# A change to a kernel

A Trainium2 kernel in Tile for eight cores. Each change is traced through the code before it is run; then its result is given, and at the end why.

## The inputs

From the reference program:

~~~python
kernel_name = 'mk_cond_resid_d4_seqx_r2_3bbf1d'
~~~

The reference program's inputs, by name, type and shape, before any split over the cores:

~~~text
x: bfloat16 [128, 128, 2048]
cond_128: bfloat16 [128, 128]
fside_S_0: bfloat16 [128]
L0_cond_weight: bfloat16 [128, 32, 9]
L0_cond_c_weight: bfloat16 [128, 128]
L1_cond_W0: bfloat16 [128, 128]
L1_cond_b0: bfloat16 [128]
L1_cond_W1: bfloat16 [128, 128]
L1_cond_b1: bfloat16 [128]
L1_cond_W2: bfloat16 [128, 8]
L1_cond_b2: bfloat16 [8]
L1_cond_weight: bfloat16 [8, 128, 128, 1]
L1_cond_bias_k: bfloat16 [8, 128]
L2_cond_weight: bfloat16 [128, 32, 9]
L2_cond_c_weight: bfloat16 [128, 128]
L3_cond_W0: bfloat16 [128, 128]
L3_cond_b0: bfloat16 [128]
L3_cond_W1: bfloat16 [128, 128]
L3_cond_b1: bfloat16 [128]
L3_cond_W2: bfloat16 [128, 8]
L3_cond_b2: bfloat16 [8]
L3_cond_weight: bfloat16 [8, 128, 128, 1]
L3_cond_bias_k: bfloat16 [8, 128]
~~~

## The kernel

This version passes the check below.

~~~python
from contextlib import ExitStack
import ml_dtypes
import numpy as np
import concourse.bass as bass
import concourse.tile as tile
from concourse import mybir
from concourse.kernels.custom_comms.operand import get_peer_info
from concourse.libnrt import PhysicalAddress, logical_to_physical_core_id
BF = mybir.dt.bfloat16
F32 = mybir.dt.float32
ACT = mybir.ActivationFunctionType
ALU = mybir.AluOpType
AX = mybir.AxisListType
ENG = mybir.EngineType
R = 8
W = R - 1
ARRIVAL = (0, 1, 3, 4, 2, 5, 6)
C = 128
L = 2048
T = 9
H = 4
SEG = 512
ALL_STEPS = 3
STEPS = 18
TWICE = ALL_STEPS + W * STEPS - 128
SPARE = W - 2
NRX = 4
NX = 3
HALVES = (((0, 1024), (1024, 1024)), ((0, 1020), (1020, 1028)))
def input_shard_spec():
    return {}
def _constants():
    p = np.arange(128)[:, None]
    q = np.arange(128)[None, :]
    cols = [p == q, p % 32 == q % 32, p % 64 == q % 64, p // 64 == np.arange(2), p // 32 % 2 == np.arange(2), p // 32 == np.arange(4)]
    return np.concatenate([c.astype(np.float32) for c in cols], axis=1).astype(ml_dtypes.bfloat16)
def _core(rank_logical):
    return PhysicalAddress.from_phys(logical_to_physical_core_id(rank_logical))
def kernel(tc, ins, outs):
    with ExitStack() as es:
        es.enter_context(tc.manual_schedule(engines={ENG.PE, ENG.Activation, ENG.DVE, ENG.SP, ENG.Pool}))
        _kernel(tc, es, ins, outs)
def _kernel(tc, es, ins, outs):
    nc = tc.nc
    out = outs[0]
    x = ins["x"]
    groups = [list(range(R))]
    const = es.enter_context(tc.sbuf_pool(name="const", bufs=1))
    work = es.enter_context(tc.sbuf_pool(name="work", bufs=2))
    zpool = es.enter_context(tc.sbuf_pool(name="z", bufs=3))
    psum = es.enter_context(tc.psum_pool(name="psum", bufs=1))
    def load_wk(eng, j):
        t = const.tile([128, 8, 128], BF, name=f"wk{j}")
        eng.dma_start(out=t[:], in_=ins[f"{layer[j]}_cond_weight"].rearrange("k o i a -> o k (i a)"))
        return t
    layer = ("L1", "L3")
    convs = ("L0", "L2")
    pid = nc.sync.partition_id()
    first = nc.s_assert_within(
        STEPS * pid - (STEPS - ALL_STEPS) * ((pid + W) // R) - TWICE * (pid // W), 0, 128 - STEPS,
        skip_runtime_bounds_check_because="partition_id is in range(8)",
    )
    rx = [const.tile([128, W, L], BF, name=f"rx{i}") for i in range(NRX)]
    xt = [const.tile([128, L + 2 * H], BF, name=f"x{i}") for i in range(NX)]
    x2t = [const.tile([128, L + 2 * H], BF, name=f"xm{i}") for i in range(2)]
    def bank(which, k):
        return psum.tile([128, 512], F32, name=f"ps{which}{k}")
    def banks(which):
        return [bank(which, k) for k in range(4)]
    def load(eng, name, shape, src):
        t = const.tile(shape, BF, name=name)
        eng.dma_start(out=t[:], in_=src)
        return t
    def load_x(s):
        def go():
            nc.sync.dma_start(
                out=xt[s % NX][:, H:H + L],
                in_=x[bass.ds(first + s, 1)].rearrange("b p l -> p (b l)"),
            )
        if s < ALL_STEPS:
            go()
        else:
            with tc.If(pid != 0):
                go()
    def sends(s):
        return [k for k in ARRIVAL if k != SPARE or s < STEPS - TWICE]
    def row(v):
        return v.rearrange("(a n) -> a n", a=1)
    wl, cw, mlp = [None] * 2, [None] * 2, {}
    def load_wl(eng, j):
        wl[j] = load(eng, f"wl{j}", [32, 4, 32 * T], ins[f"{convs[j]}_cond_weight"].rearrange("(g o) i t -> o g (i t)", g=4))
    def load_cw(eng, j):
        cw[j] = load(eng, f"cw{j}", [128, 128], ins[f"{convs[j]}_cond_c_weight"][:, :])
    def load_w(eng, nm, j):
        v = ins[f"{layer[j]}_cond_{nm}"]
        mlp[nm, j] = load(eng, f"{nm}_{j}", list(v.shape), v[:, :])
    def load_b(eng, nm, j):
        v = ins[f"{layer[j]}_cond_{nm}"]
        mlp[nm, j] = load(eng, f"{nm}_{j}", [1, v.shape[0]], row(v))
    for nm in ("b0", "b1", "b2"):
        for j in range(2):
            load_b(nc.gpsimd, nm, j)
    fs = load(nc.gpsimd, "fs", [128, 1], ins["fside_S_0"].rearrange("(n a) -> n a", a=1))
    for j in range(2):
        load_w(nc.gpsimd, "bias_k", j)
    cst = load(nc.scalar, "cst", [128, 392], nc.inline_tensor(_constants(), name="own_consts")[:, :])
    ident = cst[:, 0:128]
    rep = cst[:, 128:256]
    rep64 = cst[:, 256:384]
    pair = cst[:, 384:386]
    quad = cst[:, 388:392]
    load_wl(nc.scalar, 0)
    load_w(nc.scalar, "W0", 0)
    load_w(nc.scalar, "W1", 0)
    load_w(nc.scalar, "W1", 1)
    cond = const.tile([STEPS, C], BF, name="cond")
    nc.sync.dma_start(out=cond[:], in_=ins["cond_128"][bass.ds(first, STEPS), :])
    load_w(nc.sync, "W0", 1)
    xs = x[bass.ds(first, 1)]
    nc.sync.dma_start(out=xt[0][:, H:H + 1040], in_=xs[:, :, 0:1040].rearrange("b p l -> p (b l)"))
    load_w(nc.sync, "W2", 0)
    load_w(nc.sync, "W2", 1)
    load_cw(nc.sync, 0)
    tiny = const.tile([1, STEPS], BF, name="tiny")
    warm = const.tile([128, 512], BF, name="warm")
    ones = const.tile([1, STEPS], BF, name="ones")
    nc.vector.memset(ones[:], 1.0)
    nc.vector.memset(warm[:], 0.0)
    nc.scalar.activation(tiny[:], ones[:], ACT.Gelu)
    wk = [load_wk(nc.scalar, 0)]
    load_wl(nc.sync, 1)
    load_cw(nc.sync, 1)
    wk.append(load_wk(nc.sync, 1))
    nc.sync.dma_start(out=xt[0][:, H + 1040:H + L], in_=xs[:, :, 1040:L].rearrange("b p l -> p (b l)"))
    load_x(1)
    for t in (*xt, *x2t):
        nc.vector.memset(t[:, 0:H], 0.0)
        nc.vector.memset(t[:, H + L:], 0.0)
    load_x(2)
    gm = const.tile([128, 2], F32, name="gm")
    nc.vector.tensor_copy(gm[:], cst[:, 386:388])
    diag = const.tile([128, 4, 128], BF, name="diag")
    nc.vector.memset(diag[:], 0.0)
    for g in range(4):
        nc.vector.tensor_copy(diag[:, g, 32 * g:32 * g + 32], rep[:, 32 * g:32 * g + 32])
    wc = [const.tile([128, T, 64], BF, name=f"wc{j}") for j in range(2)]
    cwr = [const.tile([128, 2, 2, 64], BF, name=f"cwr{j}") for j in range(2)]
    cbias = [const.tile([128, 2, STEPS], F32, name=f"cb{j}") for j in range(2)]
    wt = [const.tile([128, 2, 512], BF, name=f"wt{j}") for j in range(2)]
    wcn = [const.tile([128, T, 32], BF, name=f"wcn{j}") for j in range(2)]
    cwn = [const.tile([128, 4, 4, 32], BF, name=f"cwn{j}") for j in range(2)]
    cbn = [const.tile([128, 4, STEPS], F32, name=f"cbn{j}") for j in range(2)]
    cT = const.tile([128, STEPS], BF, name="cT")
    arep = const.tile([STEPS, 16, 32], BF, name="arep")
    abc = const.tile([128, 4, STEPS], F32, name="abc")
    aT = const.tile([8, 2, STEPS], BF, name="aT")
    mbias = const.tile([128, 2, STEPS], F32, name="mbias")
    mm = nc.tensor.matmul
    def conv_weights(j, ps):
        v = wl[j][:].rearrange("o g (i t) -> o g i t", t=T)
        for t in range(T):
            o = ps[:, 32 * t:32 * t + 32]
            mm(o, v[:, :, :, t], ident[0:32, 0:32], start=True, stop=t != H)
            if t == H:
                mm(o, rep[0:32, :], ident[0:32, 0:32], start=False, stop=True)
    def conv_weights_out(j, ps):
        v = ps.rearrange("p (t o) -> p t o", t=T)
        nc.vector.tensor_scalar(wc[j][:, :, 0:32], v, gm[:, 0:1], None, ALU.mult)
        nc.scalar.activation(wc[j][:, :, 32:64], v, ACT.Identity, scale=gm[:, 1:2])
    def ctx_weights(j, ps):
        mm(ps, cw[j][:], ident, start=True, stop=True)
    def ctx_weights_out(j, ps):
        if j:
            narrow = const.tile([128, 128], BF, name="narrow")
            nc.scalar.copy(narrow[:], ps)
            ps = narrow[:]
        dup = ps.rearrange("p (r o) -> p r o", r=2).unsqueeze(2).to_broadcast([128, 2, 2, 64])
        (nc.gpsimd if j else nc.vector).tensor_copy(cwr[j][:], dup)
    def conv_bias(j, ps):
        for r in range(2):
            mm(ps[:, STEPS * r:STEPS * (r + 1)], cwr[j][:, r].rearrange("p c o -> p (c o)"), cT[:], start=True, stop=True)
    def conv_bias_out(j, ps):
        nc.vector.tensor_tensor(cbias[j][:], ps.rearrange("p (r s) -> p r s", r=2), side[:].unsqueeze(2).to_broadcast([128, 2, STEPS]), ALU.add)
    def narrow_weights(j):
        nc.gpsimd.tensor_tensor(wcn[j][:], wc[j][:, :, 0:32], wc[j][:, :, 32:64], ALU.add)
        v = cwr[j][:, :, 0].rearrange("p r (g o) -> p r g o", g=2)
        for r in range(2):
            nc.gpsimd.tensor_copy(cwn[j][:, 2 * r:2 * r + 2], v[:, r].unsqueeze(2).to_broadcast([128, 2, 4, 32]))
    def narrow_bias(j, ps):
        for g in range(4):
            mm(ps[:, STEPS * g:STEPS * (g + 1)], cwn[j][:, g].rearrange("p c o -> p (c o)"), cT[:], start=True, stop=True)
    def narrow_bias_out(j, ps):
        nc.vector.tensor_tensor(cbn[j][:], ps.rearrange("p (g s) -> p g s", g=4), siden[:].unsqueeze(2).to_broadcast([128, 4, STEPS]), ALU.add)
    def mix_weights(j, ps):
        flat = diag[:].rearrange("p g o -> p (g o)")
        for h in range(2):
            if h:
                mm(ps[h][:], ident, flat, start=True, stop=False)
            for g in range(4):
                for q in range(4):
                    mm(ps[h][32 * q:32 * q + 32, 128 * g:128 * g + 128], wk[j][:, 4 * h + q, 32 * g:32 * g + 32], ident,
                       start=not h, stop=not h or g == 3, tile_position=(0, 32 * q))
        nc.vector.tensor_tensor(wt[j][:, 0], ps[0][:], flat, ALU.add)
        nc.scalar.copy(wt[j][:, 1], ps[1][:])
    acc, y, m, x2 = {}, {}, {}, {}
    def span(j, half):
        return (0, L) if half is None else HALVES[j][half]
    def strips(j, half):
        n = span(j, half)[1]
        k = -(-n // (2 * SEG))
        return k, n // (2 * k)
    def taps(s, j, w, lo=0, hi=T, half=None):
        k, n = strips(j, half)
        if lo == 0:
            acc[s, j, half] = banks(w)[0:2 * k]
        src = x2[s] if j else xt[s % NX]
        ps = acc[s, j, half]
        at = span(j, half)[0]
        for t in range(lo, hi):
            if half is None:
                for g in range(4):
                    for c in range(4):
                        mm(
                            ps[g][32 * c:32 * c + 32, :],
                            wcn[j][32 * g:32 * g + 32, t],
                            src[32 * g:32 * g + 32, SEG * c + t:SEG * c + t + SEG],
                            start=t == 0, stop=t == T - 1, tile_position=(32 * g, 32 * c),
                        )
                continue
            for b in range(k):
                for r in range(2):
                    for c in range(2):
                        col = at + n * (2 * b + c) + t
                        mm(
                            ps[k * r + b][64 * c:64 * c + 64, 0:n],
                            wc[j][64 * r:64 * r + 64, t],
                            src[64 * r:64 * r + 64, col:col + n],
                            start=t == 0, stop=t == T - 1, tile_position=(64 * r, 64 * c),
                        )
    def conv_out(s, j, half=None):
        k, n = strips(j, half)
        y[s, j, half] = work.tile([128, 4, SEG], BF, name=f"y{j}")
        for g, ps in enumerate(acc.pop((s, j, half))):
            b = cbn[j][:, g, s:s + 1] if half is None else cbias[j][:, g // k, s:s + 1]
            o = y[s, j, half][:, g, 0:n]
            if g % 2:
                nc.scalar.activation(o, ps[:, 0:n], ACT.Identity, bias=b)
            else:
                nc.vector.tensor_scalar_add(o, ps[:, 0:n], b)
    def select(s, j, wide=False):
        n = 32 if wide else 128
        sel = work.tile([128, 2, n], BF, name=f"sel{n}{j}")
        for h in range(2):
            nc.vector.tensor_scalar(sel[:, h], rep[:, 0:n], abc[:, 2 * j + h, s:s + 1], None, ALU.mult)
        return sel
    def aggregate(s, j, ps, sel=None, wide=False, dve=False):
        sel = sel or select(s, j, wide)
        n = 2 if wide else 4
        ps = ps[:, 0:128 * n]
        for h in range(2):
            if wide:
                v = wt[j][:, h].rearrange("p (r g o) -> p r g o", r=2, g=2)
                for q in range(4):
                    mm(ps[32 * q:32 * q + 32, :], sel[:, h], v[:, :, q % 2], start=h == 0, stop=h == 1, tile_position=(0, 32 * q))
            else:
                mm(ps, sel[:, h], wt[j][:, h], start=h == 0, stop=h == 1)
        m[s, j] = mt = work.tile([128, n, 128], BF, name=f"m{n}{j}")
        mt = mt[:].rearrange("p r o -> p (r o)")
        if dve:
            nc.vector.tensor_copy(mt, ps)
        else:
            nc.scalar.copy(mt, ps)
    def conv(s, j, w, agg=True):
        taps(s, j, w, 0, 6)
        if agg:
            aggregate(s, j, bank(w ^ 1, 0)[:])
        taps(s, j, w, 6, T)
        conv_out(s, j)
        if j == 0 and s + NX < STEPS:
            load_x(s + NX)
    def mix(s, j, w, half=None, parts=1):
        at = span(j, half)[0]
        k, n = strips(j, half)
        if j:
            if half != 1 or parts == 2:
                outz[s] = zpool.tile([128, L], BF, name="z")
            dst = outz[s]
        else:
            x2[s] = x2t[s % 2]
            dst = x2[s][:, H:H + L]
        yy, mt = y.pop((s, j, half)), m[s, j]
        ps = banks(w)[0:2 * k]
        if half is None:
            for g in range(4):
                for c in range(4):
                    mm(
                        ps[c][:], mt[32 * c:32 * c + 32, g], yy[32 * c:32 * c + 32, g],
                        start=g == 0, stop=g == 3, tile_position=(32 * c, 0),
                    )
        else:
            for b in range(k):
                for r in range(2):
                    for c in range(2):
                        mm(
                            ps[2 * b + c][:, 0:n], mt[64 * c:64 * c + 64, r], yy[64 * c:64 * c + 64, k * r + b, 0:n],
                            start=r == 0, stop=r == 1, tile_position=(64 * c, 0),
                        )
        b = mbias[:, j, s:s + 1]
        for c in range(2 * k):
            o = dst[:, at + n * c:at + n * c + n]
            if c % 2:
                nc.scalar.activation(o, ps[c][:, 0:n], ACT.Identity, bias=b)
            else:
                nc.vector.tensor_scalar_add(o, ps[c][:, 0:n], b)
        if j and parts == 2:
            emit(s, outz[s], half)
        elif j and half != 0:
            emit(s, outz[s])
    outz = {}
    cc = es.enter_context(tc.collective(replica_groups=groups, shared_outs=[b[:] for b in rx], sems=W * NRX + NRX // 2))
    def credit(s):
        return cc.sems[W * NRX + s % NRX // 2]
    def emit(s, z, half=None):
        at, n = span(1, half)
        b = rx[s % NRX]
        u = NRX - 1 if half else s % NRX
        slots = cc.sems[W * u:W * (u + 1)]
        for arm in tc.SwitchCoreId([ENG.Pool], n=128):
            r = arm.logical % R
            if r == 0:
                if s == 0 and not half:
                    cc.wait_entry_barrier(synchronizes=[])
                if 0 < s <= STEPS - NRX and s % 2 == 0:
                    old = [(s - 2) % NRX, (s - 1) % NRX]
                    for k in sends(s + NRX - 2):
                        p = get_peer_info(arm.pa, _core(arm.logical + 1 + k))
                        lanes = [1 << i for i in range(16) if p.peer_dma_mask >> i & 1]
                        cc.remote_sem_update(credit(s - 2), pid=p.peer_pid, routing_id=p.peer_routing_id,
                                             dma_engine_mask=lanes[(W * (s // 2) + k) % len(lanes)], release=[rx[o][:, k] for o in old])
                for k in sends(s):
                    lanes = get_peer_info(_core(arm.logical + 1 + k), arm.pa).peer_dma_mask.bit_count()
                    cc.wait_inc(slots[k], lanes, acquire=[b[:, k, at:at + n]])
            elif r - 1 in sends(s):
                if s == NRX - 1 or s > NRX and s % 2 == 0:
                    cc.wait_inc(credit(max(s, NRX)), 1, block_collective=True)
                p = get_peer_info(arm.pa, _core(arm.logical - r))
                cc.remote_dma(b[:, r - 1, at:at + n], z[:, at:at + n], remote_sem=slots[r - 1], pid=p.peer_pid,
                              routing_id=p.peer_routing_id, dma_engine_mask=p.peer_dma_mask)
        with tc.If(pid == 0):
            if s < ALL_STEPS:
                nc.sync.dma_start(out=out[s, :, at:at + n], in_=z[:, at:at + n])
            for k in sends(s):
                nc.sync.dma_start(out=out[ALL_STEPS + STEPS * k - TWICE * (k == W - 1) + s, :, at:at + n], in_=b[:, k, at:at + n])
    p0, p1, *p23 = banks(1)
    at = 32 * T
    def area(n):
        nonlocal at
        at += n
        return p0[:, at - n:at]
    def busy(n):
        for k in range(n):
            mm(p23[0][:], warm[:, 0:128], warm[:], start=True, stop=True)
    busy(6)
    conv_weights(0, p1[:, 0:32 * T])
    conv_weights_out(0, p1[:, 0:32 * T])
    ps = area(STEPS)
    mm(ps, cond[:], ident[0:STEPS, 0:STEPS], start=True, stop=True)
    nc.vector.tensor_copy(cT[:], ps)
    busy(2)
    def hidden(nm, bn, h):
        ps = area(2 * STEPS)
        new = const.tile([128, 2, STEPS], BF, name=f"h{nm}")
        for j in range(2):
            o = ps[:, STEPS * j:STEPS * (j + 1)]
            mm(o, mlp[nm, j][:], h[j], start=True, stop=False)
            mm(o, mlp[bn, j][:], ones[:], start=False, stop=True)
        nc.scalar.activation(new[:].rearrange("p j s -> p (j s)"), ps, ACT.Gelu)
        return [new[:, j] for j in range(2)]
    h = hidden("W0", "b0", [cT[:], cT[:]])
    busy(1)
    h = hidden("W1", "b1", h)
    nc.scalar.activation(tiny[:], h[1][0:1], ACT.Exp)
    taps(0, 0, 0, 0, 2, half=0)
    logits = area(16)[0:STEPS]
    for j in range(2):
        o = logits[:, 8 * j:8 * j + 8]
        mm(o, h[j], mlp["W2", j][:], start=True, stop=False)
        mm(o, ones[:], mlp["b2", j][:], start=False, stop=True)
    nmax = const.tile([STEPS, 2], F32, name="nmax")
    sums = const.tile([STEPS, 2], F32, name="sums")
    rs = const.tile([STEPS, 2], F32, name="rs")
    att = const.tile([STEPS, 2, 8], F32, name="att")
    nc.vector.tensor_reduce(nmax[:], logits.rearrange("s (j k) -> s j k", j=2), AX.X, ALU.max, negate=True)
    for j in range(2):
        nc.scalar.activation(att[:, j], logits[:, 8 * j:8 * j + 8], ACT.Exp, bias=nmax[:, j:j + 1], accum_out=sums[:, j:j + 1])
    fsq = const.tile([128, 2], BF, name="fsq")
    fsqn = const.tile([128, 4], BF, name="fsqn")
    side = const.tile([128, 2], F32, name="side")
    siden = const.tile([128, 4], F32, name="siden")
    nc.gpsimd.tensor_tensor(fsq[:], pair, fs[:].to_broadcast([128, 2]), ALU.mult)
    nc.gpsimd.tensor_tensor(fsqn[:], quad, fs[:].to_broadcast([128, 4]), ALU.mult)
    spread = [area(2 * STEPS), bank(0, 2)[:, 0:4 * STEPS]]
    def replicate(j):
        nc.vector.tensor_scalar(arep[:, 8 * j:8 * j + 8], att[:, j].unsqueeze(2).to_broadcast([STEPS, 8, 32]), rs[:, j:j + 1], None, ALU.mult)
    def broadcast(j):
        for q in range(2):
            mm(spread[j][:, STEPS * q:STEPS * (q + 1)], arep[:, 8 * j + 4 * q:8 * j + 4 * q + 4].rearrange("s k i -> s (k i)"),
               ident[0:STEPS, 0:STEPS], start=True, stop=True)
    def broadcast_out(j):
        nc.vector.tensor_copy(abc[:, 2 * j:2 * j + 2].rearrange("p q s -> p (q s)"), spread[j][:, 0:2 * STEPS])
    taps(0, 0, 0, 2, 4, half=0)
    ctx_weights(0, p1[:, 288:416])
    ctx_weights_out(0, p1[:, 288:416])
    taps(0, 0, 0, 4, 6, half=0)
    nc.vector.reciprocal(rs[:], sums[:])
    replicate(0)
    replicate(1)
    conv_bias(0, p1[:, 416:416 + 2 * STEPS])
    mm(p1[:, 500:502], rep64, fsq[:], start=True, stop=True)
    mm(p1[:, 504:508], rep, fsqn[:], start=True, stop=True)
    mix_weights(0, p23)
    taps(0, 0, 0, 6, 7, half=0)
    broadcast(0)
    broadcast_out(0)
    sel = select(0, 0, True)
    nc.vector.tensor_copy(side[:], p1[:, 500:502])
    conv_bias_out(0, p1[:, 416:416 + 2 * STEPS])
    taps(0, 0, 0, 7, 8, half=0)
    broadcast(1)
    ps = spread[1][:, 2 * STEPS:4 * STEPS]
    for j in range(2):
        mm(ps[0:8, STEPS * j:STEPS * (j + 1)], arep[:, 8 * j:8 * j + 8, 0], ident[0:STEPS, 0:STEPS], start=True, stop=True)
    nc.vector.tensor_copy(aT[:].rearrange("k j s -> k (j s)"), ps[0:8])
    nc.vector.tensor_copy(siden[:], p1[:, 504:508])
    broadcast_out(1)
    taps(0, 0, 0, 8, T, half=0)
    aggregate(0, 0, p23[0][:], sel, wide=True)
    conv_out(0, 0, half=0)
    ps = p23[1][:, 0:2 * STEPS]
    for j in range(2):
        mm(ps[:, STEPS * j:STEPS * (j + 1)], mlp["bias_k", j][:], aT[:, j], start=True, stop=True)
    nc.vector.tensor_copy(mbias[:].rearrange("p j s -> p (j s)"), ps)
    conv_weights(1, p1[:, 0:32 * T])
    ctx_weights(1, p1[:, 288:416])
    conv_weights_out(1, p1[:, 0:32 * T])
    ctx_weights_out(1, p1[:, 288:416])
    mix(0, 0, 0, half=0)
    sel = select(0, 1, True)
    mix_weights(1, p23)
    narrow_weights(0)
    narrow_weights(1)
    taps(0, 1, 0, 0, 5, half=0)
    conv_bias(1, p0[:, 64:64 + 2 * STEPS])
    conv_bias_out(1, p0[:, 64:64 + 2 * STEPS])
    aggregate(0, 1, p1[:], sel, wide=True)
    sel = select(1, 0)
    taps(0, 1, 0, 5, T, half=0)
    conv_out(0, 1, half=0)
    aggregate(1, 0, p23[0][:], sel)
    nb = [p23[1][:, 128 * j:128 * j + 4 * STEPS] for j in range(2)]
    for j in range(2):
        narrow_bias(j, nb[j])
    for j in range(2):
        narrow_bias_out(j, nb[j])
    sel = select(1, 1)
    mix(0, 1, 0, half=0, parts=2)
    taps(0, 0, 1, 0, 5, half=1)
    aggregate(1, 1, bank(0, 0)[:], sel)
    sel = [select(2, 0)]
    taps(0, 0, 1, 5, T, half=1)
    load_x(3)
    conv_out(0, 0, half=1)
    taps(1, 0, 0, 0, 3)
    mix(0, 0, 1, half=1)
    taps(1, 0, 0, 3, T)
    load_x(4)
    conv_out(1, 0)
    taps(0, 1, 1, 0, 5, half=1)
    mix(1, 0, 0)
    taps(0, 1, 1, 5, T, half=1)
    conv_out(0, 1, half=1)
    taps(1, 1, 0, 0, 3)
    mix(0, 1, 1, half=1, parts=2)
    sel += [select(2, 1), select(3, 0)]
    taps(1, 1, 0, 3, 7)
    aggregate(2, 0, bank(1, 0)[:], sel[0])
    taps(1, 1, 0, 7, T)
    conv_out(1, 1)
    taps(2, 0, 1, 0, 3)
    mix(1, 1, 0)
    taps(2, 0, 1, 3, T)
    load_x(5)
    conv_out(2, 0)
    aggregate(2, 1, bank(0, 0)[:], sel[1])
    aggregate(3, 0, bank(0, 1)[:], sel[2], dve=True)
    mix(2, 0, 1)
    taps(3, 0, 0, 0, 3)
    sel = [select(3, 1), select(4, 0)]
    taps(2, 1, 1)
    conv_out(2, 1)
    taps(3, 0, 0, 3, 5)
    mix(2, 1, 1)
    taps(3, 0, 0, 5, T)
    load_x(6)
    conv_out(3, 0)
    aggregate(3, 1, bank(1, 0)[:], sel[0])
    aggregate(4, 0, bank(1, 1)[:], sel[1], dve=True)
    mix(3, 0, 0)
    for s in range(4, STEPS):
        conv(s, 0, 1, s > 4)
        conv(s - 1, 1, 0, s > 4)
        mix(s, 0, 1)
        mix(s - 1, 1, 0)
    conv(STEPS - 1, 1, 1)
    mix(STEPS - 1, 1, 0)
~~~

## The check

Each version is built for the chip and then run in the instruction-level simulator with its race detector on. The run must end, and the outputs must be finite and agree with the reference within bounds. A version can fail by a data race, a semaphore race, a deadlock, NaN or inf, wrong values, a read of memory that it has not written, or a refusal by the build. The simulator fills memory that was never written with NaN and refuses most reads of bytes that still belong to an earlier tile. Tile gives a tile its slot at its first write; tiles of one tag take their slots in the order in which the code first writes them, while other ready work may be reordered; a deadlock over slots is found when the kernel is built. The race detector takes semaphore waits and drains, with what follows from them, as order. Queue order serves between TensorE's matmuls and transposes, except in the row-tile case below; on another engine it does not order a compute instruction's write after an earlier compute instruction's read, whatever the distance. It also counts as data races, when nothing orders them, two engines on one PSUM bank and 32-partition quadrant, reads included; two matmuls from different row tiles of one tiling mode into one bank and quadrant; and two Pool instructions in which different Q7 cores both read or both write the same 16 partitions, the cores being counted from each operand's start partition. A wait on an engine's compute instruction covers its earlier compute instructions. Most reads of SBUF or PSUM bytes last written under another tensor's name are refused, padding included.

## Change 1, to the kernel above

~~~diff
--- before.py
+++ after.py
@@ -143,7 +143,7 @@
     nc.vector.memset(diag[:], 0.0)
     for g in range(4):
         nc.vector.tensor_copy(diag[:, g, 32 * g:32 * g + 32], rep[:, 32 * g:32 * g + 32])
-    wc = [const.tile([128, T, 64], BF, name=f"wc{j}") for j in range(2)]
+    wc = [const.tile([128, 2, T, 32], BF, name=f"wc{j}") for j in range(2)]
     cwr = [const.tile([128, 2, 2, 64], BF, name=f"cwr{j}") for j in range(2)]
     cbias = [const.tile([128, 2, STEPS], F32, name=f"cb{j}") for j in range(2)]
     wt = [const.tile([128, 2, 512], BF, name=f"wt{j}") for j in range(2)]
@@ -165,8 +165,8 @@
                 mm(o, rep[0:32, :], ident[0:32, 0:32], start=False, stop=True)
     def conv_weights_out(j, ps):
         v = ps.rearrange("p (t o) -> p t o", t=T)
-        nc.vector.tensor_scalar(wc[j][:, :, 0:32], v, gm[:, 0:1], None, ALU.mult)
-        nc.scalar.activation(wc[j][:, :, 32:64], v, ACT.Identity, scale=gm[:, 1:2])
+        nc.vector.tensor_scalar(wc[j][:, 0], v, gm[:, 0:1], None, ALU.mult)
+        nc.scalar.activation(wc[j][:, 1], v, ACT.Identity, scale=gm[:, 1:2])
     def ctx_weights(j, ps):
         mm(ps, cw[j][:], ident, start=True, stop=True)
     def ctx_weights_out(j, ps):
@@ -182,7 +182,7 @@
     def conv_bias_out(j, ps):
         nc.vector.tensor_tensor(cbias[j][:], ps.rearrange("p (r s) -> p r s", r=2), side[:].unsqueeze(2).to_broadcast([128, 2, STEPS]), ALU.add)
     def narrow_weights(j):
-        nc.gpsimd.tensor_tensor(wcn[j][:], wc[j][:, :, 0:32], wc[j][:, :, 32:64], ALU.add)
+        nc.gpsimd.tensor_tensor(wcn[j][:], wc[j][:, 0], wc[j][:, 1], ALU.add)
         v = cwr[j][:, :, 0].rearrange("p r (g o) -> p r g o", g=2)
         for r in range(2):
             nc.gpsimd.tensor_copy(cwn[j][:, 2 * r:2 * r + 2], v[:, r].unsqueeze(2).to_broadcast([128, 2, 4, 32]))
@@ -233,7 +233,7 @@
                         col = at + n * (2 * b + c) + t
                         mm(
                             ps[k * r + b][64 * c:64 * c + 64, 0:n],
-                            wc[j][64 * r:64 * r + 64, t],
+                            wc[j][64 * r:64 * r + 64, :, t],
                             src[64 * r:64 * r + 64, col:col + n],
                             start=t == 0, stop=t == T - 1, tile_position=(64 * r, 64 * c),
                         )
@@ -380,7 +380,7 @@
     busy(1)
     h = hidden("W1", "b1", h)
     nc.scalar.activation(tiny[:], h[1][0:1], ACT.Exp)
-    taps(0, 0, 0, 0, 2, half=0)
+    taps(0, 0, 0, 0, 4, half=0)
     logits = area(16)[0:STEPS]
     for j in range(2):
         o = logits[:, 8 * j:8 * j + 8]
@@ -408,7 +408,6 @@
                ident[0:STEPS, 0:STEPS], start=True, stop=True)
     def broadcast_out(j):
         nc.vector.tensor_copy(abc[:, 2 * j:2 * j + 2].rearrange("p q s -> p (q s)"), spread[j][:, 0:2 * STEPS])
-    taps(0, 0, 0, 2, 4, half=0)
     ctx_weights(0, p1[:, 288:416])
     ctx_weights_out(0, p1[:, 288:416])
     taps(0, 0, 0, 4, 6, half=0)
@@ -418,11 +417,11 @@
     conv_bias(0, p1[:, 416:416 + 2 * STEPS])
     mm(p1[:, 500:502], rep64, fsq[:], start=True, stop=True)
     mm(p1[:, 504:508], rep, fsqn[:], start=True, stop=True)
-    mix_weights(0, p23)
     taps(0, 0, 0, 6, 7, half=0)
     broadcast(0)
     broadcast_out(0)
     sel = select(0, 0, True)
+    mix_weights(0, p23)
     nc.vector.tensor_copy(side[:], p1[:, 500:502])
     conv_bias_out(0, p1[:, 416:416 + 2 * STEPS])
     taps(0, 0, 0, 7, 8, half=0)
@@ -433,8 +432,8 @@
     nc.vector.tensor_copy(aT[:].rearrange("k j s -> k (j s)"), ps[0:8])
     nc.vector.tensor_copy(siden[:], p1[:, 504:508])
     broadcast_out(1)
+    aggregate(0, 0, p23[0][:], sel, wide=True)
     taps(0, 0, 0, 8, T, half=0)
-    aggregate(0, 0, p23[0][:], sel, wide=True)
     conv_out(0, 0, half=0)
     ps = p23[1][:, 0:2 * STEPS]
     for j in range(2):
@@ -443,8 +442,8 @@
     conv_weights(1, p1[:, 0:32 * T])
     ctx_weights(1, p1[:, 288:416])
     conv_weights_out(1, p1[:, 0:32 * T])
+    mix(0, 0, 0, half=0)
     ctx_weights_out(1, p1[:, 288:416])
-    mix(0, 0, 0, half=0)
     sel = select(0, 1, True)
     mix_weights(1, p23)
     narrow_weights(0)
~~~

### Trace

1. The hunks in order:
 - `wc` changes from `[128, T, 64]` to `[128, 2, T, 32]`.
 - `conv_weights_out` writes `wc[j][:, 0]` (DVE) and `wc[j][:, 1]` (ACT).
 - `narrow_weights` reads those two planes on Pool.
 - `taps` takes the stationary operand `wc[j][64r:64r+64, :, t]`.
 - Taps 2 and 3 of step 0, half 0 move ahead of the logits (banks ps00, ps01).
 - The old `taps(0, 0, 0, 2, 4, half=0)` line goes.
 - `mix_weights(0, p23)` moves behind `select(0, 0, True)` (banks ps12, ps13).
 - `aggregate(0, 0, p23[0][:], ...)` moves ahead of tap 8.
 - `mix(0, 0, 0, half=0)` moves ahead of `ctx_weights_out(1, ...)`.

2. Layout of `wc`. The old row held 9*64 = 576 bf16 and the new one 2*9*32 = 576, so space is equal. Old column 64t+o held the gm[:,0] value for o<32 and gm[:,1] for o in 32..63. New element h*288+32t+o holds the same value at (h,t,o). The slice `[:, t]` walks h then o, giving 64 columns in the same order. At t=0 the runs start at elements 0 and 288, at t=4 at 128 and 416, at t=8 at 256 and 544, ending at 575. All stay within the row.

3. Is a stationary operand with two free dims legal? It is 64 partitions, then (step 288, count 2), (step 1, count 32). Partitions come from dim 0 only, as the Trainium skill's SBUF page requires, and starts are multiples of 64 bytes. `conv_weights` already passes `v[:, :, :, t]`, shape [32,4,32], as a stationary operand. Here M = 2*32 = 64 matches `ps[...][64 * c:64 * c + 64, 0:n]` and tile position (64r, 64c). Nothing shown restricts the two-dim form to untiled matmuls.

4. Writers and readers of `wc`. The DVE and ACT outputs are [128,9,32], as is `v = ps.rearrange("p (t o) -> p t o", t=T)`. The two planes are disjoint and together cover all 576 elements before the first tap. Pool adds `wc[j][:, 0]` and `wc[j][:, 1]`, both [128,9,32], into `wcn[j][:]` of that shape. All start at partition 0, so each Q7 core keeps to its own 16 partitions. The sum at (t,o) is unchanged.

5. Early taps. `span(0,0)` is (0,1024); `strips` gives k=1, n=512. `taps(0,0,0,0,4)` opens ps00 for r=0 and ps01 for r=1, with `start=t == 0`. At t=3, c=1 the columns are 515..1026. The first x load covers H..H+1039, that is columns 4..1043, and the memset covers columns 0..3; both are issued before. Could the tap list lose or repeat a tap? The calls are now 0-4, 4-6, 6-7, 7-8, 8-9: each tap once, in order, stop at 8. Row tiles r=0 and r=1 go to different banks and c to different quadrants, so no row tiles share a bank and quadrant.

6. Neighbours of the early taps. Logits go to `area(16)` in ps10, while the accumulating groups live in ps00 and ps01. The unused ps02 and ps03 handles from `banks(0)` are never written, so they hold no slot, and `bank(0, 2)` for `spread[1]` is written later under its own handle. The removed line held only PE work, and `ctx_weights_out(0)` still precedes `conv_bias(0)`, which reads cwr[0].

7. `mix_weights(0)` after `select`. `select(0,0,True)` reads `rep` and `abc[:, 0:2]`, written by `broadcast_out(0)` just before; it does not need wt. `broadcast(0)` reads arep and writes ps10, not ps12 or ps13. Then PE fills ps12 with 16 single-shot groups, and ps13 with the identity matmul of diag, `start=True`, followed by 16 additions with `start=False`. DVE writes wt[0][:,0] and ACT wt[0][:,1]. Does any DVE work queued earlier wait for those? `broadcast_out(0)` waits only on `broadcast(0)`, which precedes `mix_weights` on PE. No cycle forms.

8. `aggregate` before tap 8. It reads `sel` and wt[0], whose writers are both issued earlier. It overwrites ps12 columns 0..255 after DVE's read of ps12; that write-after-read is within one tile, which Tile tracks. Its start flags clear written-bits in ps12 only; the Trainium skill's PSUM page limits the clearing to that bank and the written quadrants, so the partial sums in ps00 and ps01 survive. For each q, h=0 starts and h=1 adds, both with K=128 from row 0. The ACT copy into m20 then comes ahead of `conv_out`'s ACT work, as it did. `conv_out` still follows tap 8. PE waits for wt, and wt's producers need only earlier PE work, so no deadlock.

9. `bias_k` then writes ps13 columns 0..35 after ACT's read of ps13 for wt[0][:,1]; the same-tile dependency covers it. `mbias` is written before the moved `mix`, which reads `mbias[:, 0, 0:1]`.

10. `mix(0,0,0,half=0)` ahead of `ctx_weights_out(1)`. It needs y0 and m20, both already issued, and takes ps00 and ps01 after `conv_out` reads the accumulators. Its ACT and DVE outputs write x2t[0] columns 4..1027. ACT then copies p1[:, 288:416] to `narrow`, with Pool filling cwr[1]. Could p1 be overwritten in between? Its next writer is `aggregate(0, 1, p1[:], ...)`, still after `ctx_weights_out(1)` in program order, so it waits for that read. `conv_bias(1)` and `narrow_weights(1)`, the users of cwr[1], also remain later. ACT's `mix` work waits on PE matmuls that need neither narrow nor cwr[1].

11. Tags and ranges. sel320, m20 and y0 keep their order of first writes within each tag, so rotation is unchanged. For the next conv, half 0 is (0,1020) with n=510; the highest column read is 510+8+509 = 1027, the last that `mix` wrote. The collective and its semaphores are untouched.

12. The riskiest new access is the two-run stationary `wc[j][64 * r:64 * r + 64, :, t]`; its 64 columns match the old order and the strided stationary in `conv_weights` shows the form accepted. Each moved block keeps its producers ahead and its bank's later writers behind. The forecast is a pass, with a small remainder for an operand check on the tiled form.

Verdict before the run: it passes the check (chance of passing: 91 in 100).

### Result

The version was refused by the build.

~~~text
AssertionError: matmul: the stationary operand (lhsT) lowers to [[576, 64], [288, 2], [1, 32]], which must be a [K, M] pattern with exactly one free dimension (got 3 dims including the partition dim); slice or rearrange lhsT so its free dims merge (the compiler back end: "RHS AP can only have one free dimension")
~~~

## Trying a fix

The message refuses a stationary operand lowered to `[[576, 64], [288, 2], [1, 32]]`: one free dimension is allowed. That is `wc[j][64 * r:64 * r + 64, :, t]` in `taps`: rows of 2*9*32 = 576, 64 partitions, planes 9*32 = 288 apart, 32 adjacent columns. The dims merge only if the plane step is 32 times the column step, and 288 is not 32. The new `wc` shape set this off. `v[:, :, :, t]` in `conv_weights` is no precedent: its steps 288 and 9 merge, since 32*9 = 288. The repair must supply merging steps while keeping two contiguous planes. Shape `[128, 2, 32, T]` gives steps 288 and 9, hence one run `[9, 64]`; returning to `[128, T, 64]` would drop the planes. Writer and Pool views must follow. `wcn` and `cwn` stationaries already merge.

~~~diff
--- before.py
+++ after.py
@@ -144,5 +144,5 @@
     for g in range(4):
         nc.vector.tensor_copy(diag[:, g, 32 * g:32 * g + 32], rep[:, 32 * g:32 * g + 32])
-    wc = [const.tile([128, 2, T, 32], BF, name=f"wc{j}") for j in range(2)]
+    wc = [const.tile([128, 2, 32, T], BF, name=f"wc{j}") for j in range(2)]
     cwr = [const.tile([128, 2, 2, 64], BF, name=f"cwr{j}") for j in range(2)]
     cbias = [const.tile([128, 2, STEPS], F32, name=f"cb{j}") for j in range(2)]
@@ -165,5 +165,5 @@
                 mm(o, rep[0:32, :], ident[0:32, 0:32], start=False, stop=True)
     def conv_weights_out(j, ps):
-        v = ps.rearrange("p (t o) -> p t o", t=T)
+        v = ps.rearrange("p (t o) -> p o t", t=T)
         nc.vector.tensor_scalar(wc[j][:, 0], v, gm[:, 0:1], None, ALU.mult)
         nc.scalar.activation(wc[j][:, 1], v, ACT.Identity, scale=gm[:, 1:2])
@@ -183,5 +183,5 @@
         nc.vector.tensor_tensor(cbias[j][:], ps.rearrange("p (r s) -> p r s", r=2), side[:].unsqueeze(2).to_broadcast([128, 2, STEPS]), ALU.add)
     def narrow_weights(j):
-        nc.gpsimd.tensor_tensor(wcn[j][:], wc[j][:, 0], wc[j][:, 1], ALU.add)
+        nc.gpsimd.tensor_tensor(wcn[j][:].rearrange("p t o -> p o t"), wc[j][:, 0], wc[j][:, 1], ALU.add)
         v = cwr[j][:, :, 0].rearrange("p r (g o) -> p r g o", g=2)
         for r in range(2):
@@ -234,5 +234,5 @@
                         mm(
                             ps[k * r + b][64 * c:64 * c + 64, 0:n],
-                            wc[j][64 * r:64 * r + 64, :, t],
+                            wc[j][64 * r:64 * r + 64, :, :, t],
                             src[64 * r:64 * r + 64, col:col + n],
                             start=t == 0, stop=t == T - 1, tile_position=(64 * r, 64 * c),
~~~

Element (h, o, t) sits at 288h + 9o + t, so the tap slice is 64 columns of step 9 in the old order, ending at most at 575. Both writers and the Pool sum use matching [128, 32, 9] shapes, and `wcn` keeps its layout. Space and partitions are unchanged. The new risks are the permuted views and a fault among the moved blocks hidden by the refusal; the recounted producers and bank users show none, so a pass is likely. Chance of passing: 88 in 100.

The patched version passed the check.

The run confirms that one merged free dimension satisfies the build, and that the moved blocks pass with it; it tested no hunk alone, and the patched version was not run on a chip. The patch cures the fault and keeps the planes and every move. It gives up adjacent weight columns: stationary and `wcn` writes now step, and the two writers read PSUM with step 32. Tap-major `[128, T, 2, 32]` would also merge, with half-planes in 32-element runs.

## Why change 1 failed

The deciding rule is the message's own: a stationary operand is a [K, M] pattern with exactly one free dimension, whatever number of logical dims its slice shows. The first call to reach it is `taps(0, 0, 0, 0, 4, half=0)`, at t=0. Before the change, `[128, T, 64]` sliced at `t` gave 64 adjacent elements, which is one free dimension by construction.

On a chip. The build refuses this version, so no program exists and nothing reaches a chip.

The trace in hindsight. Step 3 went wrong. It found the pattern, "(step 288, count 2), (step 1, count 32)", then accepted it because "`conv_weights` already passes `v[:, :, :, t]`, shape [32,4,32], as a stationary operand". It compared logical shapes and did not compute the steps of its example, a multiplication that the printed code allows.

Step 3's last line, "Nothing shown restricts the two-dim form to untiled matmuls", asked about tiling, while the limit holds for these matmuls whether tiled or untiled. Step 12 named this access as the riskiest and repeated the false comparison. Step 2's run starts hold: they already showed two runs 288 elements apart. The patched version keeps every moved block and passes, so the run shows no second fault behind the refusal.

To carry over. When a change reorders a weight tile's dims, write out the [step, count] pairs of each matmul's stationary slice and check that the free dims merge into one. Compute the same pairs for any slice used as precedent, because a slice with several logical dims may still merge.
